# A change to a kernel

A Trainium2 kernel in raw Bass. Each change is traced through the code before it is run; then its result is given, and at the end why.

## The inputs

From the reference program:

~~~python
kernel_name = 'mk_conv_preact_d4_conv_nchw128_c5f77c'
~~~

The reference program's inputs, by name, type and shape:

~~~text
x: float32 [8, 128, 56, 56]
L0_conv_W_qkv: float32 [128, 384]
L0_conv_b_qkv: float32 [384]
L0_conv_lepe_w: float32 [128, 1, 3, 3]
L0_conv_lepe_b: float32 [128]
L0_conv_W_o: float32 [128, 128]
L0_conv_b_o: float32 [128]
L1_conv_gamma: float32 [128]
L1_conv_beta: float32 [128]
L1_conv_w_in: float32 [256, 128]
L1_conv_b_in: float32 [256]
L1_conv_w_ih: float32 [512, 256]
L1_conv_b_ih: float32 [512]
L1_conv_w_hh: float32 [512, 512]
L1_conv_b_hh: float32 [512]
L1_conv_w_out: float32 [128, 512]
L1_conv_b_out: float32 [128]
L2_conv_w3: float32 [128, 128, 3, 3]
L2_conv_w1: float32 [128, 128]
L2_conv_b: float32 [128, 128]
L3_conv_w1: float32 [128, 128, 3, 3]
L3_conv_w2: float32 [128, 128, 3, 3]
L3_conv_gamma1: float32 [128]
L3_conv_beta1: float32 [128]
L3_conv_mean1: float32 [128]
L3_conv_var1: float32 [128]
L3_conv_gamma2: float32 [128]
L3_conv_beta2: float32 [128]
L3_conv_mean2: float32 [128]
L3_conv_var2: float32 [128]
~~~

## The kernel

This version passes the check below. Parts that the changes do not touch are left out, as marked.

~~~python
import concourse.bass as bass
from concourse import mybir
from contextlib import ExitStack
# ... lines 4 to 9 stand in the diff
B, C, H, W = 8, 128, 56, 56
HW = H * W
ROWS = 8
BLK = ROWS * W
NBLK = H // ROWS
GROUP = 4
GN_EPS = 1e-5
NWIN = 7
WIN = H // NWIN
P2 = NWIN * NWIN
W2 = WIN * WIN
HEADS = 8
HD = C // HEADS
TOPK = 4
KEYS = TOPK * W2
PAIRS = HEADS // 2
QSCALE = float(C) ** -0.5
STRIP = 32
STRIPS = C // STRIP
STACK = 3 * STRIP
RIN, RH = 256, 512
NI, NH = RIN // 128, RH // 128
SEG = 16
L = HW // SEG
WARM = 56
COLS = B * SEG
HANDOVER_TOL = 2.0 ** -17
PM = L // 2
PW = WARM // 2
PA = PM + PW
STAT = L // NBLK
# ... lines 41 to 47 stand in the diff
    e.wait_ge(done, d0 + 1)
    e.tensor_tensor(tmp, v, r, ALU.mult).then_inc(done, 1)
    e.wait_ge(done, d0 + 2)
    e.tensor_tensor(tmp, tmp, r, ALU.mult).then_inc(done, 1)
    e.wait_ge(done, d0 + 3)
    e.tensor_scalar(tmp, tmp, -0.5, 1.5, ALU.mult, ALU.add).then_inc(done, 1)
    e.wait_ge(done, d0 + 4)
    e.tensor_tensor(r, r, tmp, ALU.mult).then_inc(done, 1)
    e.wait_ge(done, d0 + 5)
def rnn(nc, mk, a, X, bank, A, Bb, gn_tensor, gn_vector, gn_scalar, x1_dram, g_dram, s_gd, s_mvw, passed):
    CH = 2 * COLS
    with ExitStack() as ctx:
        sb, _, sem = mk(ctx)
        w_in = sb("w_in", [C, RIN])
        w_ih = sb("w_ih", [128, NI, RH])
        w_hh = sb("w_hh", [128, NH, RH])
        w_out = sb("w_out", [128, NH, C])
        vecs = sb("vecs", [C, 3])
        b_in = sb("b_in", [128, NI])
        bg = sb("bg", [128, 2, NH])
        ones = sb("ones", [128, 1])
        e1, e2, mu = sb("e1", [C, B]), sb("e2", [C, B]), sb("mu", [C, 4])
        A2 = sb("A2", [C, B, SEG])
        B2 = sb("B2", [C, B, SEG])
        mvp = sb("mvp", [C, B, 2])
        pin = [sb(f"w_in_{k}", [C, RIN], F32R) for k in ("hi", "lo")]
# ... lines 74 to 86 left out
        flag = sb("flag", [1, 1], U32)
# ... lines 88 to 108 left out
        def xcols(tok, k=2):
            return X[:, bass.ds(tok, COLS * L)].rearrange("p (c l) -> p l c", l=L)[:, 0:k, :]
# ... lines 111 to 149 left out
        def tensor_pair(pe, P, I, q, y=None, more=True, save=False, seeded=None):
# ... lines 151 to 154 left out
            if more:
# ... lines 156 to 181 left out
        def scalar_pair(act, P, I, q, Y=None, more=True, kept=False):
            state(act, P, q, 0, Y)
            if more:
# ... lines 185 to 188 left out
        def split_pair(pool, P, Y, q):
            pool.wait_ge(s_yd, Y + 1)
            for tt in range(2):
# ... lines 192 to 196 left out
                pool.tensor_tensor(hp[1][:, 2 * q + tt], h[:, 2 * q + tt], hp[0][:, 2 * q + tt].bitcast(F32),
                                   ALU.subtract).then_inc(s_sp, 1)
        def normalise(dve, I, q, tok):
# ... lines 200 to 209 left out
            dve.tensor_tensor(xp[1][:, q], xa[:], xp[0][:, q].bitcast(F32), ALU.subtract).then_inc(s_xa, 1)
        def shrink(dve, P, I, q):
            dve.wait_ge(s_inp, I + 2)
            dve.wait_ge(s_tz, I * 2 + 2)
            for i in range(NI):
                dve.scalar_tensor_tensor(inp[:, i, :], bank[4 + q][:, i * CH:(i + 1) * CH], b_in[:, i:i + 1],
                                         tz[:, q, i, :], ALU.add, ALU.subtract).then_inc(s_i32, 1)
# ... lines 217 to 220 left out
            dve.tensor_tensor(ip[1][:, q], inp[:], ip[0][:, q].bitcast(F32), ALU.subtract).then_inc(s_inp, 1)
# ... lines 222 to 225 left out
        def vector_pair(dve, P, I, q, tok, y=None, more=2):
            if more > 0:
# ... lines 228 to 230 left out
            if more > 1:
# ... lines 232 to 240 left out
        def first_tensor(pe):
            def body(k, y0, y1, more=True, save=False):
                tensor_pair(pe, k * 2, k * 2, 0, k * 2 - 1 - PW if y0 else None, True, save)
                tensor_pair(pe, k * 2 + 1, k * 2 + 1, 1, k * 2 - PW if y1 else None, more, save)
# ... lines 245 to 260 left out
        def again_tensor(pe, P0, I0, Y0, seeded):
            def body(k, y0, y1, more=True, seeded=None):
                tensor_pair(pe, k * 2 + P0, k * 2 + I0, 0, k * 2 + Y0 - 1 if y0 else None, True, False, seeded)
                tensor_pair(pe, k * 2 + P0 + 1, k * 2 + I0 + 1, 1, k * 2 + Y0 if y1 else None, more)
# ... lines 265 to 270 left out
        def first_scalar(act):
            def body(k, y, more=True, save=False, kept=False):
                for q in range(2):
# ... lines 274 to 276 left out
                    scalar_pair(act, P, P, q, P - PW if y else None, more or q == 0, kept and q == 1)
# ... lines 278 to 289 left out
        def again_scalar(act, P0, I0, Y0):
            def body(k, more=True):
                for q in range(2):
                    scalar_pair(act, k * 2 + P0 + q, k * 2 + I0 + q, q, k * 2 + Y0 + q, more or q == 0)
# ... lines 294 to 301 left out
        def piece_stats(dve, n, nth, piece, Y0):
            dve.wait_ge(s_yd, nth * (STAT // 2) + (Y0 + STAT // 2 + 2))
            passed(dve)
            dve.bn_stats(x2s[:, bass.ds((n * NBLK + piece) * 6, 6)],
                         X[:, bass.ds(n * HW + piece * STAT, HW)].rearrange("p (s l) -> p s l", l=L)[:, :, 0:STAT])\
# ... lines 307 to 385 left out
        with nc.Block() as block:
            @block.sync
            def _(sp):
# ... lines 389 to 392 left out
                with sp.Fori(0, WB) as k:
                    for q in range(2):
                        sp.wait_ge(s_gs, (k * 2 + q) * NH + NH)
                        passed(sp)
                        sp.dma_start(g_dram[bass.ds(k * 2 + q, 1)].rearrange("u p f -> (u p) f"),
# ... lines 398 to 402 left out
                with sp.Fori(1, WB) as k:
                    for q in range(2):
                        sp.wait_ge(s_sd, (k * 2 + q) * NH - NH)
                        passed(sp)
                        sp.dma_start(gst[:, q].rearrange("p m f -> p (m f)"),
                                     g_dram[bass.ds(k * 2 + q, 1)].rearrange("u p f -> (u p) f")).then_inc(s_gl[q], 16)
                sp.wait_ge(s_flag, 1)
                bad = sp.value_load(flag[0:1, 0:1], min_val=0, max_val=1)
                with sp.If(bad > 0):
# ... lines 412 to 419 left out
            def _(pool):
# ... lines 421 to 430 left out
                for n, (w, parts) in enumerate(((w_in, pin), (w_ih, pih), (w_out, pout))):
                    pool.wait_ge(s_wh, n + 1)
                    pool.tensor_tensor(parts[1][:], w[:], parts[0][:].bitcast(F32), ALU.subtract).then_inc(s_ws, 1)
# ... lines 434 to 438 left out
                with pool.If(bad > 0):
# ... lines 440 to 442 left out
            def _(act):
# ... lines 444 to 448 left out
                act.activation(mu[:, 2:3], mu[:, 1:2], ACT.Sqrt).then_inc(s_bnr, 1)
# ... lines 450 to 455 left out
                with act.If(bad > 0):
# ... lines 457 to 459 left out
            def _(dve):
# ... lines 461 to 469 left out
                link(dve.tensor_tensor(e1[:], A[:], mvi[:, :, 0], ALU.mult))
                link(dve.tensor_tensor(e1[:], e1[:], Bb[:], ALU.add))
                link(dve.tensor_reduce(mu[:, 0:1], e1[:], AXX, ALU.add))
                link(dve.tensor_scalar(mu[:, 0:1], mu[:, 0:1], 1.0 / B, None, ALU.mult))
                link(dve.tensor_scalar(e1[:], e1[:], mu[:, 0:1], None, ALU.subtract))
                link(dve.tensor_tensor(e1[:], e1[:], e1[:], ALU.mult))
                link(dve.tensor_tensor(e2[:], A[:], A[:], ALU.mult))
# ... lines 477 to 481 left out
                rsqrt_vector(dve, mu[:, 2:3], mu[:, 1:2], mu[:, 3:4], s_bn, n_bn[0])
                n_bn[0] += 5
                link(dve.tensor_tensor(mu[:, 2:3], mu[:, 2:3], vecs[:, 0:1], ALU.mult))
                link(dve.tensor_scalar(e1[:], A[:], mu[:, 2:3], None, ALU.mult))
                link(dve.tensor_scalar(e2[:], Bb[:], mu[:, 0:1], mu[:, 2:3], ALU.subtract, ALU.mult))
# ... lines 487 to 497 left out
                dve.tensor_tensor(d, h[:, 3].rearrange("p k c -> p (k c)"), mid[:].rearrange("p k c -> p (k c)"),
                                  ALU.subtract).then_inc(s_ver, 1)
# ... lines 500 to 509 left out
                with dve.If(bad > 0):
# ... lines 511 to 525 left out
            def _(pe):
# ... lines 527 to 536 left out
                with pe.If(bad > 0):
# ... lines 538 to 559 left out
def split_points(dve, raw, tmp, u_hi, u_lo, done, d0):
# ... lines 561 to 564 left out
    dve.wait_ge(done, d0 + 1)
    dve.tensor_scalar(even, even, 0.5, None, ALU.mult).then_inc(done, 1)
    dve.wait_ge(done, d0 + 2)
# ... lines 568 to 570 left out
    dve.wait_ge(done, d0 + 4)
    dve.tensor_copy(hi[:, :, 2:4, :], both).then_inc(done, 1)
    dve.wait_ge(done, d0 + 6)
    dve.tensor_tensor(lo[:, :, 0:2, :], w[:, :, 0:3:2, :], hi[:, :, 0:2, :].bitcast(F32), ALU.subtract).then_inc(done, 1)
    dve.tensor_tensor(lo[:, :, 2:4, :], both, hi[:, :, 2:4, :].bitcast(F32), ALU.subtract).then_inc(done, 1)
SPLIT_STEPS = 8
def masked_conv(nc, mk, a, X, bank, A, Bb, gn_tensor, gn_vector, gn_scalar, s_gd, s_bst, s_mvw, image_stats, passed):
    NQ = NRB * B
    with ExitStack() as ctx:
        sb, _, sem = mk(ctx)
# ... lines 581 to 598 left out
        with nc.Block() as block:
# ... lines 600 to 605 left out
            def _(pool):
                def lo(q):
                    for h in range(2):
                        pool.wait_ge(s_hi, 2 * q + h + 1)
                        pool.tensor_tensor(halves(v[:, q % 3, 1], h), halves(pts, h),
                                           halves(v[:, q % 3, 0], h).bitcast(F32), ALU.subtract).then_inc(s_lo, 1)
# ... lines 612 to 619 left out
            def _(act):
                gn_scalar(act, 1)
                act.wait_ge(s_gd, 2 * GN_DVE)
                def z_block(n, b):
                    if n >= 2:
                        act.wait_ge(s_pt, 2 * NRB * (n - 1))
                    act.activation(z[:, n % 2, 1 + b * RB:1 + (b + 1) * RB, 1:1 + W],
                                   xrows(n * NRB + b).rearrange("p (r c) -> p r c", c=W), ACT.Identity,
                                   bias=Bb[:, n:n + 1], scale=A[:, n:n + 1]).then_inc(s_z, 1)
# ... lines 629 to 648 left out
            def _(dve):
# ... lines 650 to 657 left out
                def points(q):
# ... lines 659 to 666 left out
                    dve.tensor_tensor(t[SLOT[0]], d[0], d[2], ALU.subtract)
                    dve.tensor_tensor(t[SLOT[3]], d[1], d[3], ALU.subtract).then_inc(s_pt, 1)
# ... lines 669 to 671 left out
                    dve.tensor_tensor(t[SLOT[2]], d[2], d[1], ALU.subtract).then_inc(s_pt, 1)
# ... lines 673 to 729 left out
def conv_pair(nc, mk, a, X, bank, A, Bb, gn_tensor, gn_vector, gn_scalar, xblk, passed, s_gd, out):
    NQ = 2 * NRB * B
    with ExitStack() as ctx:
        sb, _, sem = mk(ctx)
# ... lines 734 to 769 left out
        with nc.Block() as block:
# ... lines 771 to 783 left out
            def _(pool):
# ... lines 785 to 789 left out
                def lo(q):
                    for h in range(2):
                        pool.wait_ge(s_hi, 2 * q + h + 1)
                        pool.tensor_tensor(halves(v[:, q % 3, 1], h), halves(pts, h),
                                           halves(v[:, q % 3, 0], h).bitcast(F32), ALU.subtract).then_inc(s_lo, 1)
# ... lines 795 to 803 left out
            def _(act):
                gn_scalar(act, 2)
                act.wait_ge(s_k, 1)
                act.activation(root[:], tmp[:], ACT.Sqrt).then_inc(s_kr, 1)
                act.wait_ge(s_gd, 3 * GN_DVE)
                def z_block(n, b):
                    if n:
                        act.wait_ge(s_pt, 2 * (2 * NRB * (n - 1) + NRB))
                    act.activation(z[:, 1 + b * RB:1 + (b + 1) * RB, 1:1 + W],
                                   xrows(n, b).rearrange("p (r c) -> p r c", c=W), ACT.Identity,
                                   bias=Bb[:, n:n + 1], scale=A[:, n:n + 1]).then_inc(s_z, 1)
# ... lines 815 to 820 left out
                def first(q):
# ... lines 822 to 824 left out
                    if i:
                        act.activation(y[:, q % 2], xrows(n, b), ACT.Identity, bias=tb[:, n:n + 1], scale=A[:, n:n + 1])\
# ... lines 827 to 858 left out
            def _(dve):
# ... lines 860 to 863 left out
                rsqrt_vector(dve, root[:], tmp[:], sv[:], s_k, 1)
# ... lines 865 to 868 left out
                dve.tensor_tensor(tv[:], v4[:, :, 1], tmp[:], ALU.subtract).then_inc(s_k, 1)
                dve.wait_ge(s_k, 9)
                dve.tensor_scalar(tb[:], Bb[:], tv[:, 1:2], None, ALU.add).then_inc(s_k, 1)
                dve.tensor_scalar(diag[:], diag[:], sv[:, 1:2], None, ALU.mult).then_inc(s_dg, 1)
                def points(q):
# ... lines 874 to 881 left out
                    dve.tensor_tensor(t[SLOT[0]], d[0], d[2], ALU.subtract)
                    dve.tensor_tensor(t[SLOT[3]], d[1], d[3], ALU.subtract).then_inc(s_pt, 1)
# ... lines 884 to 886 left out
                    dve.tensor_tensor(t[SLOT[2]], d[2], d[1], ALU.subtract).then_inc(s_pt, 1)
# ... lines 888 to 959 left out
def program(nc, a, out, last_stage=4):
    root = ExitStack()
    with root:
# ... lines 963 to 967 left out
            def sem(n):
                return ctx.enter_context(nc.semaphore(n))
            return sb, ps, sem
        sb, psm, sem = mk(root)
# ... lines 972 to 980 left out
        bank = [psm(f"bank{i}", [128, 512]) for i in range(8)]
# ... lines 982 to 984 left out
        A = sb("A", [C, B])
        Bb = sb("Bb", [C, B])
# ... lines 987 to 1002 left out
        def gn_vector(e, g):
            d0 = GN_DVE * g
            e.wait_ge(s_mvw, B * (g + 1))
            e.wait_ge(s_gp, GN_PE * g + 1)
            e.tensor_copy(gm[:], bank[7][:, 0:B]).then_inc(s_gd, 1)
            e.wait_ge(s_gd, d0 + 1)
            e.tensor_tensor(gd[:], mv[:, :, 0], gm[:], ALU.subtract).then_inc(s_gd, 1)
            e.wait_ge(s_gd, d0 + 2)
            e.tensor_tensor(gv[:], gd[:], gd[:], ALU.mult).then_inc(s_gd, 1)
            e.wait_ge(s_gd, d0 + 3)
            e.tensor_tensor(gv[:], gv[:], mv[:, :, 1], ALU.add).then_inc(s_gd, 1)
            e.wait_ge(s_gp, GN_PE * g + 2)
            e.tensor_scalar(gv[:], bank[7][:, 0:B], GN_EPS, None, ALU.add).then_inc(s_gd, 1)
            e.wait_ge(s_root, g + 1)
            rsqrt_vector(e, A[:], gv[:], gd[:], s_gd, d0 + 5)
            e.scalar_tensor_tensor(Bb[:], gm[:], -1.0, A[:], ALU.mult, ALU.mult).then_inc(s_gd, 1)
            e.wait_ge(s_gd, d0 + 11)
        def gn_scalar(e, g):
            e.wait_ge(s_gd, GN_DVE * g + 5)
            e.activation(A[:], gv[:], ACT.Sqrt).then_inc(s_root, 1)
        def image_stats(e, n, done, stats=bn):
            e.wait_ge(s_bst, done + 1)
            passed(e)
            e.bn_aggr(mv1[:], stats[:].rearrange("p b s -> p (b s)")).then_inc(s_mv1, 1)
            e.wait_ge(s_mv1, done + 1)
            e.tensor_copy(mv[:, bass.ds(n, 1), :], mv1[:].unsqueeze(1)).then_inc(s_mvw, 1)
        def xblk(n, b):
            return X[:, bass.ds(n * HW + b * BLK, BLK)]
        with ExitStack() as c0:
# ... lines 1032 to 1038 stand in the diff
            s_w = sem("weights_loaded")
            s_padz = sem("pads_zero")
            s_xb = sem("xb_ready")
            s_pq, s_pk, s_pv, s_pV = sem("q_product"), sem("k_product"), sem("v_product"), sem("vtok_product")
            s_q, s_k, s_v, s_V = sem("q_ready"), sem("k_ready"), sem("v_ready"), sem("vtok_ready")
            s_rep = [sem(f"v_rows_stacked{i}") for i in range(2)]
            s_ve, s_vi = sem("v_edges_stored"), [sem("v_rows_stored_even"), sem("v_rows_stored_odd")]
            s_vst = [sem("v_stored_even"), sem("v_stored_odd")]
            s_qs, s_bq = sem("raw_window_sums"), sem("query_bias_ready")
            s_xs = sem("window_sums_scaled")
            s_wp, s_ws = sem("window_sums_product"), sem("window_sums_ready")
            s_lg = sem("logits_product")
            s_tk = sem("topk_steps")
            s_row = sem("routes_ready")
            s_kg, s_vg = sem("keys_gathered"), [sem(f"values_gathered{i}") for i in range(3)]
            s_S = sem("scores_product")
            s_mx, s_ex = sem("score_max"), sem("exp_done")
            s_rd, s_r3 = sem("first_reciprocals"), sem("last_reciprocal")
            s_nP, s_nF = sem("probs_normalised"), sem("first_probs_normalised")
            s_T, s_Tc = sem("probs_turned"), sem("turned_copied")
            s_O, s_o, s_om = sem("attended_product"), sem("attended_ready"), sem("attended_half")
            s_out, s_ev = sem("out_product"), sem("out_added")
            s_lp, s_le = sem("lepe_product"), sem("lepe_copied")
            s_cst, s_cp = sem("consts_ready"), sem("consts_product")
            s_bak = sem("x1_saved")
            w_qkv = sb("w_qkv", [C, 3 * C])
# ... lines 1065 to 1076 left out
            ident = sb("ident", [C, C])
            qT = sb("qT", [C, P2, 2 * W2])
            kT = sb("kT", [C, HW])
            oT = sb("oT", [C, 2, BLK])
            vpad = sb("vpad", [C, H + 2, W + 2])
            vrow = sb("v_rows", [STACK, 2, STRIPS, ROWS, W + 2])
            lp = sb("lepe", [C, 2, BLK])
            vst = sb("vst", [C, 2, 4, C])
            qs = sb("qs", [C, P2])
            ks = sb("ks", [C, P2])
            lg = sb("lg", [P2, P2])
            m8 = sb("m8", [P2, 8])
            ix = sb("ix", [P2, 8], U32)
            row = sb("row", [1, P2 * TOPK], U32)
            kg = sb("kg", [C, 2, KEYS])
            vg = sb("vg", [C, 3, 2, C])
            Pr = sb("Pr", [C, 2, PAIRS, KEYS])
            PT = sb("PT", [C, 2, PAIRS * 2 * C])
            xb = PT[:, 0, 0:2 * BLK].rearrange("p (s k) -> p s k", s=2)
            nmx = sb("nmx", [C, 2, PAIRS])
            den = sb("den", [C, 2, PAIRS])
            rden = sb("rden", [C, 2, PAIRS])
            oh = sb("oh", [C, W2])
            NW = 10
            STORED = 32
# ... lines 1102 to 1108 stand in the diff
                for h in range(2):
                    FILL_AT[NWIN * (b + 1) + 2 + h].append(("out", b, 0, h))
            for b in range(2, NBLK):
                for i, w in enumerate((4, 5, 6, 7, 8, 8) if b > 2 else (5, 6, 6, 7, 8, 8)):
                    FILL_AT[NWIN * (b - 2) + w].append(("lepe", b, i // 2, i % 2))
            COPY_AT = {NWIN * (b - 2) + 8: b for b in range(2, NBLK)}
            STACK_AT = {2: 2, 8: 3, 12: 4, 18: 5, 25: 6}
            def routes(e, w):
                return nc.values_load_multi_w_load_instructions(
                    row[0:1, bass.ds(w * TOPK, TOPK)], engines=[e.engine], min_val=0, max_val=P2 - 1,
                    skip_runtime_bounds_check_because="positions among P2 values")[1]
            def input_stats(dve, m, b):
                dve.bn_stats(bni[:, b, :], xblk(m, b)).then_inc(s_ib, 1)
            def input_aggregate(dve, m):
                dve.wait_ge(s_ib, m * NBLK + NBLK)
                passed(dve)
                dve.bn_aggr(mi, bni[:].rearrange("p b s -> p (b s)")).then_inc(s_ia, 1)
            def input_mean_tensor(pe, m):
# ... lines 1127 to 1156 stand in the diff
                return nc.s_assert_within(n + 1, 1, B - 1, skip_runtime_bounds_check_because="n < B - 1 here")
            def fetch(e, source, r, slot):
                e.dma_start(vg[64 * (r % 2):64 * (r % 2) + 64, slot, r // 2, :],
                            v_dram[bass.ds(source, 1)].rearrange("u k c -> (u k) c")).then_inc(s_vg[slot], 16)
            with nc.Block() as block:
                @block.sync
                def _(sp):
                    sp.dma_start(group4[:], a["group4"]).then_inc(s_w4, 16)
                    sp.dma_start(X[:, 0:HW], x_in[0]).then_inc(s_ldx[0], 16)
                    for dst, src in ((w_qkv[:], a["w_qkv"]), (w_o[:], a["w_o"]), (lw[:], a["lepe_w"]),
                                     (eye[:], a["eye"]),
                                     (vec[:, 0:3], a["b_qkv"]), (vec[:, 3:4], a["lepe_b"]), (vec[:, 4:5], a["b_o"]),
                                     (eo[:], a["even_odd"]),
                                     (ident[:], a["ident"]),
                                     (vec[:, 5:6], a["b_q"])):
                        sp.dma_start(dst, src, allow_slow_non_contiguous=True).then_inc(s_w, 16)
                    for n in range(1, B):
                        sp.dma_start(X[:, n * HW:(n + 1) * HW], x_in[n]).then_inc(s_ldx[min(n, 2)], 16)
                    sp.wait_ge(s_padz, BORDERS)
                    for edge in (0, H + 1):
                        sp.dma_start(v_img[:, edge], vpad[:, edge, :]).then_inc(s_ve, 16)
                    sp.wait_ge(s_ve, 32)
                    def rows_stored(n, k):
                        sp.wait_ge(s_vi[k % 2], n * (16 * (4 - k % 2)) + 16 * ((k + 2) // 2) + 16)
                        passed(sp)
# ... lines 1182 to 1185 left out
                    with sp.Fori(0, B) as n:
                        for b in range(NBLK):
# ... lines 1188 to 1205 left out
                            sp.dma_start(v_dram[bass.ds(n * P2 + b * NWIN, 6)].rearrange("(i u) k c -> (u k) i c", u=2),
                                         vst[:, b % 2, 0:3, :]).then_inc(s_vst[b % 2], 16)
                            sp.dma_start(v_dram[bass.ds(n * P2 + b * NWIN + 6, 1)].rearrange("u k c -> (u k) c"),
# ... lines 1209 to 1238 left out
                        sp.wait_ge(s_ev, n * NBLK + NBLK + 1)
                        passed(sp)
                        sp.dma_start(x1_dram[bass.ds(n, 1)].rearrange("u c k -> (u c) k"),
                                     X[:, bass.ds(n * HW, HW)]).then_inc(s_bak, 16)
                    sp.wait_ge(s_bak, 16 * B)
                @block.gpsimd
                def _(pool):
                    zero_border(pool, vpad[:].unsqueeze(1), s_padz)
                    for sm in (s_lp, s_xb, s_V, s_tk, s_kg, s_S, s_O, s_T, s_ev, s_nP, s_ex, s_o, s_Tc, s_mx):
# ... lines 1248 to 1257 left out
                    with pool.Fori(0, B) as n:
# ... lines 1259 to 1262 left out
                        def window(w, par):
                            pool.wait_ge(s_S, (n * P2 + w) * PAIRS)
                            passed(pool)
                            for r, i in enumerate(routes(pool, w)):
                                ins = pool.tensor_copy(kg[:, par, r * W2:(r + 1) * W2], kT[:, bass.ds(i * W2, W2)])
# ... lines 1268 to 1273 left out
                                .then_inc(s_nF, 1)
                        window(0, 0)
                        window(1, 1)
                        with pool.Fori(0, (P2 - 3) // 2) as k:
                            window(k * 2 + 2, 0)
                            norm_first(k * 2, 0)
                            window(k * 2 + 3, 1)
                            norm_first(k * 2 + 1, 1)
                        window(P2 - 1, 0)
                        norm_first(P2 - 3, 0)
                        norm_first(P2 - 2, 1)
                        norm_first(P2 - 1, 0)
                    pool.wait_ge(s_S, (B * P2 + 1) * PAIRS)
                @block.scalar
                def _(act):
                    def evac_act(act, n, b):
                        par = b % 2
                        act.wait_ge(s_pq, n * NBLK + b + 1)
                        act.wait_ge(s_S, n * P2 * PAIRS + PAIRS)
                        for i in range(2):
                            ins = act.activation(qT[:, b * NWIN:(b + 1) * NWIN, i * W2:(i + 1) * W2],
                                                 bank[4 * par][:, 0:BLK].rearrange("p (w k) -> p w k", k=W2), ACT.Identity,
                                                 bias=bq[:, i:i + 1], scale=eoq[:, i:i + 1])
                        ins.then_inc(s_q, 1)
                        act.wait_ge(s_pV, n * NBLK + b + 3)
                        act.wait_ge(s_vst[par], n * (STORED * (4 - par)) + STORED * (b // 2) + 16)
# ... lines 1300 to 1306 stand in the diff
                        act.wait_ge(s_id, n * IN_DVE + IN_DVE)
                        act.wait_ge(s_O, n * P2 + 3)
                        for b in range(NBLK):
                            act.wait_ge(s_pV, n * NBLK + b + 1)
                            xw = xblk(n, b).rearrange("p (r w c) -> p w r c", r=ROWS, c=WIN)
                            act.activation(xb[:, b % 2, :].rearrange("p (w r c) -> p w r c", r=ROWS, c=WIN), xw,
                                           ACT.Identity, bias=Bb[:, bass.ds(n, 1)], scale=A[:, bass.ds(n, 1)])\
                                .then_inc(s_xb, 1)
                            if b >= 1:
                                evac_act(act, n, b - 1)
                        evac_act(act, n, NBLK - 1)
                        def exps(w, par):
                            if not isinstance(w, int):
                                act.wait_ge(s_T, n * P2 + w)
                            for j in range(PAIRS):
                                act.wait_ge(s_mx, (n * P2 + w) * PAIRS + j + 2)
                                act.activation(Pr[:, par, j, :], bank[j][:, 0:KEYS], ACT.Exp,
                                               bias=nmx[:, par, j:j + 1], accum_out=den[:, par, j:j + 1])\
                                    .then_inc(s_ex, 1)
                        def turned(w, par):
                            act.wait_ge(s_T, n * P2 + w + 2)
                            act.wait_ge(s_O, n * P2 + w + 2)
                            for i in range(2):
                                act.activation(PT[:, par, i * 512:(i + 1) * 512], bank[4 + i][:], ACT.Copy)\
                                    .then_inc(s_Tc, 1)
                        def fourth(w, slot):
                            idx = routes(act, w)
                            fetch(act, idx[TOPK - 1] + n * P2, TOPK - 1, slot)
                        act.wait_ge(s_o, n * P2 + 1)
                        def first_lepe(b):
                            act.wait_ge(s_lp, n * NBLK + b + 2)
                            act.activation(by_row(lp[:, b, :]), bank[7 - b][:, 0:BLK], ACT.Copy).then_inc(s_le, 1)
                        first_lepe(0)
                        act.wait_ge(s_vst[0], n * (STORED * 4) + STORED * 4 + 16)
                        passed(act)
                        act.wait_ge(s_vst[1], n * (STORED * 3) + STORED * 3 + 16)
                        passed(act)
                        act.wait_ge(s_row, n * 16 + 32)
                        passed(act)
                        fourth(0, 0)
                        act.wait_ge(s_T, n * P2 + 1)
                        exps(0, 0)
                        first_lepe(1)
                        with act.Fori(0, (P2 - 1) // 6) as k:
                            for i in range(6):
                                exps(k * 6 + i + 1, (i + 1) % 2)
# ... lines 1353 to 1360 stand in the diff
                    for b in range(NBLK):
                        input_stats(dve, 0, b)
                    input_aggregate(dve, 0)
                    dve.wait_ge(s_w, 16 * NW)
                    dve.tensor_scalar(eoq[:], eo[:], QSCALE, None, ALU.mult).then_inc(s_cst, 1)
                    dve.tensor_scalar(b64[:], vec[:, 0:2], float(W2), None, ALU.mult).then_inc(s_cst, 1)
                    dve.tensor_tensor(w_tap[:], eye[:].unsqueeze(1).to_broadcast([STACK, 3 * STRIPS, STRIP]),
                                      lw[:].unsqueeze(2).to_broadcast([STACK, 3 * STRIPS, STRIP]), ALU.mult).then_inc(s_cst, 1)
                    dve.wait_ge(s_cst, 1)
# ... lines 1370 to 1376 stand in the diff
                    dve.wait_ge(s_cst, 5)
                    dve.wait_ge(s_padz, BORDERS)
                    def image(n, more):
                        for b in range(NBLK):
                            par = b % 2
                            for k in SUMS_AT.get(b, ()):
                                dve.tensor_reduce(xraw[:, k * NWIN:(k + 1) * NWIN],
                                                  xblk(n, k).rearrange("p (r w c) -> p w r c", r=ROWS, c=WIN),
                                                  mybir.AxisListType.XY, ALU.add).then_inc(s_qs, 1)
                            if b == SUMS_BLOCK - 1:
                                dve.wait_ge(s_id, n * IN_DVE + IN_DVE)
                                dve.tensor_scalar(B64[:], Bb[:, bass.ds(n, 1)], float(W2), None, ALU.mult).then_inc(s_xs, 1)
                                dve.wait_ge(s_xs, n * 2 + 1)
                                dve.wait_ge(s_qs, (n + 1) * NBLK)
                                dve.tensor_scalar(xsum[:], xraw[:], A[:, bass.ds(n, 1)], B64[:, 0:1], ALU.mult, ALU.add)\
                                    .then_inc(s_xs, 1)
                            dve.wait_ge(s_pk, n * NBLK + b + 1)
                            if b == 0:
                                dve.wait_ge(s_kg, n * P2 + 1)
                            dve.tensor_scalar(kT[:, b * BLK:(b + 1) * BLK], bank[4 * par + 1][:, 0:BLK], vec[:, 1:2],
                                              None, ALU.add).then_inc(s_k, 1)
                            dve.wait_ge(s_pv, n * NBLK + b + 1)
                            if b == SUMS_BLOCK:
                                for i, sums in enumerate((qs, ks)):
                                    dve.wait_ge(s_wp, n * 2 + 2)
# ... lines 1402 to 1418 left out
                            if more:
                                if b == 0:
                                    dve.wait_ge(s_ldx[1], 16)
                                input_stats(dve, following(n), b)
# ... lines 1423 to 1425 left out
                                dve.tensor_reduce(nmx[:, par, j:j + 1], bank[j][:, 0:KEYS], AXX, ALU.max, negate=True)\
                                    .then_inc(s_mx, 1)
                        def add_out(b):
                            dve.wait_ge(s_out, n * NBLK + b + 1)
                            dve.scalar_tensor_tensor(xblk(n, b), bank[7][:, 0:BLK], cb[:, 1:2], xblk(n, b), ALU.add, ALU.add)\
                                .then_inc(s_ev, 1)
                        def copy_lepe(b):
                            dve.wait_ge(s_lp, n * NBLK + b + 2)
                            dve.wait_ge(s_o, n * P2 + (b - 1) * NWIN + 1)
                            dve.tensor_copy(by_row(lp[:, b % 2, :]), bank[7][:, 0:BLK]).then_inc(s_le, 1)
                        def out_stats(b):
                            dve.wait_ge(s_ev, n * NBLK + b + 2)
                            passed(dve)
                            return dve.bn_stats(bn[:, b, :], xblk(n, b))
                        def second(w):
                            dve.wait_ge(s_om, n * P2 + w + 1)
                            at = slice(w % NWIN * W2, (w % NWIN + 1) * W2)
                            dve.scalar_tensor_tensor(oT[:, w // NWIN % 2, at], bank[6][:, W2:2 * W2], eo[:, 1:2],
                                                     oh[:], ALU.mult, ALU.add).then_inc(s_o, 1)
                        def attended(w):
                            dve.wait_ge(s_O, n * P2 + w + 4)
                            dve.wait_ge(s_o, n * P2 + w + 1)
                            if w % NWIN == 0:
                                dve.wait_ge(s_le, n * NBLK + w // NWIN + 1)
                            at = slice(w % NWIN * W2, (w % NWIN + 1) * W2)
# ... lines 1451 to 1456 stand in the diff
                                copy_lepe(COPY_AT[w])
                            if b >= 0 and lag == ADD_LAG:
# ... lines 1459 to 1471 stand in the diff
                            dve.wait_ge(s_r3, n * P2 + w + 1)
                            dve.tensor_scalar(Pr[:, par, 3, :], Pr[:, par, 3, :], rden[:, par, 3:4], None, ALU.mult)\
                                .then_inc(s_nP, 1)
                        for w in range(P2):
                            par = w % 2
                            maxes(w, par)
                            if w >= 1:
# ... lines 1479 to 1492 stand in the diff
                        dve.wait_ge(s_mvw, n + 1)
                    with dve.Fori(0, B - 1) as n:
                        image(n, True)
                    image(B - 1, False)
                @block.tensor
                def _(pe):
                    pe.wait_ge(s_w4, 16)
                    input_mean_tensor(pe, 0)
                    input_var_tensor(pe, 0)
                    pe.wait_ge(s_cst, 4)
                    pe.matmul(bank[1][:, 0:1], w_o[:], cb[:, 0:1], start=True, stop=True).then_inc(s_cp, 1)
                    pe.wait_ge(s_cst, 5)
                    pe.wait_ge(s_padz, BORDERS)
                    def image(n, more):
                        for b in range(NBLK):
                            if b == 0:
                                pe.wait_ge(s_ex, n * P2 * PAIRS + 1)
                            if b == 1:
                                pe.wait_ge(s_Tc, n * P2 * 2 + 1)
                                pe.wait_ge(s_o, n * P2 + 1)
                                pe.wait_ge(s_ev, n * NBLK + 1)
                            par = b % 2
                            xs = xb[:, par, :]
                            bq, bk, bv, bV = bank[4 * par:4 * par + 4]
                            pe.wait_ge(s_xb, n * NBLK + b + 2)
# ... lines 1518 to 1553 left out
                        def out(b, h):
                            if h == 0:
                                pe.wait_ge(s_o, n * P2 + (b + 1) * NWIN + 1)
                                if b + 2 < NBLK:
                                    pe.wait_ge(s_le, n * NBLK + b + 3)
                                else:
                                    pe.wait_ge(s_ev, n * NBLK + b + 1)
# ... lines 1561 to 1591 left out
                                for c in range(2):
                                    ins = pe.matmul(bank[6][32 * j:32 * j + 32, 0:C],
                                                    vg[:, slot, c, 32 * j:32 * j + 32],
                                                    PT[:, par, (2 * j + c) * C:(2 * j + c + 1) * C],
                                                    start=(c == 0), stop=(c == 1))
                            ins.then_inc(s_O, 1)
                        pe.wait_ge(s_v, n * NBLK + NBLK)
                        pe.wait_ge(s_V, n * NBLK + NBLK + 1)
                        scores(0, 0)
                        pe.wait_ge(s_tk, n * 3 + 2)
                        for i in range(6):
                            lepe(1, i // 2, i % 2, bank[6])
                        scores(1, 1)
                        turn(0, 0)
                        def fill(w):
                            for what, b, dx, h in FILL_AT[w]:
                                if what == "out":
                                    if more and b == NBLK - 2 and h == 0:
                                        pe.wait_ge(s_id, following(n) * IN_DVE + 4)
                                    out(b, h)
                                else:
                                    if dx == 0 and h == 0:
                                        if b == 2:
                                            pe.wait_ge(s_le, n * NBLK + 2)
                                        else:
# ... lines 1617 to 1623 stand in the diff
                                    input_var_tensor(pe, following(n))
                        for w in range(2, P2):
                            scores(w, w % 2)
                            fill(w)
                            attend(w - 2, w % 2, (w - 2) % 3, (w - 2) // 3)
                            turn(w - 1, (w + 1) % 2)
                        attend(P2 - 2, 1, (P2 - 2) % 3, (P2 - 2) // 3)
                        turn(P2 - 1, 0)
                        attend(P2 - 1, 0, (P2 - 1) % 3, (P2 - 1) // 3)
                        out(NBLK - 1, 0)
                        out(NBLK - 1, 1)
                    with pe.Fori(0, B - 1) as n:
                        image(n, True)
                    image(B - 1, False)
        if last_stage > 1:
            rnn(nc, mk, {**a, "_mv": mv}, X, bank, A, Bb, gn_tensor, gn_vector, gn_scalar, x1_dram, g_dram, s_gd, s_mvw, passed)
        if last_stage > 2:
            masked_conv(nc, mk, a, X, bank, A, Bb, gn_tensor, gn_vector, gn_scalar, s_gd, s_bst, s_mvw, image_stats, passed)
        if last_stage > 3:
            conv_pair(nc, mk, a, X, bank, A, Bb, gn_tensor, gn_vector, gn_scalar, xblk, passed, s_gd, out)
        else:
            with nc.semaphore("stored") as s_st, nc.Block() as block:
                @block.sync
                def _(sp):
                    sp.dma_start(out.rearrange("n c h w -> c n (h w)"),
# ... lines 1649 to 1706 left out
~~~

## The check

Each version is built for the chip and then run in the instruction-level simulator with its race detector on. The run must end, and the outputs must be finite and agree with the reference within bounds. A version can fail by a data race, a semaphore race, a deadlock, NaN or inf, wrong values, a read of memory that it has not written, or a refusal by the build. The simulator fills memory that was never written with NaN and refuses most reads of bytes that still belong to an earlier tile.

## Change 1, to the kernel above

~~~diff
--- before.py
+++ after.py
@@ -4,6 +4,7 @@
 F32 = mybir.dt.float32
 F32R = mybir.dt.float32r
 U32 = mybir.dt.uint32
+I32 = mybir.dt.int32
 ACT = mybir.ActivationFunctionType
 ALU = mybir.AluOpType
 AXX = mybir.AxisListType.X
@@ -41,7 +42,7 @@
 BN_EPS = 1e-5
 BN_STEPS = 23
 GN_DVE, GN_PE = 11, 2
-IN_DVE = 12
+IN_DVE = 16
 def rsqrt_vector(e, r, v, tmp, done, d0):
     e.wait_ge(done, d0)
     e.reciprocal(r, r).then_inc(done, 1)
@@ -1032,7 +1033,7 @@
             sb, _, sem = mk(c0)
             s_ldx = [sem("first_image_loaded"), sem("second_image_loaded"), sem("images_loaded")]
             s_ib, s_ia = sem("input_block_stats"), sem("input_aggregated")
-            s_id, s_ip, s_ir = sem("input_norm_vector"), sem("input_norm_tensor"), sem("input_norm_root")
+            s_id, s_ip = sem("input_norm_vector"), sem("input_norm_tensor")
             bni, inorm = sb("bn_in", [C, NBLK, 6]), sb("input_norm", [C, 6])
             mi = inorm[:, 0:2]
             im, iv, ir, it = (inorm[:, i:i + 1] for i in range(2, 6))
@@ -1102,7 +1103,7 @@
             SUMS_AT = {0: (0, 1), 1: (2, 3), 2: (4, 5), 3: (6,)}
             SUMS_BLOCK, LOGITS_BLOCK = 4, 5
             ADD_LAG = 3
-            MEAN_AT, VAR_AT = 39, 41
+            MEAN_AT, VAR_AT = 40, 42
             HALF = BLK // 2
             FILL_AT = {w: [] for w in range(P2)}
             for b in range(NBLK - 1):
@@ -1127,30 +1128,37 @@
                 pe.wait_ge(s_ia, m + 1)
                 pe.matmul(bank[7][:, 0:1], group4[:], mi[:, 0:1], start=True, stop=True).then_inc(s_ip, 1)
             def input_mean(dve, m):
-                d0 = m * IN_DVE
                 dve.wait_ge(s_ip, m * 2 + 1)
                 dve.tensor_copy(im, bank[7][:, 0:1]).then_inc(s_id, 1)
-                dve.wait_ge(s_id, d0 + 1)
-                dve.tensor_tensor(it, mi[:, 0:1], im, ALU.subtract).then_inc(s_id, 1)
-                dve.wait_ge(s_id, d0 + 2)
-                dve.scalar_tensor_tensor(iv, it, it, mi[:, 1:2], ALU.mult, ALU.add).then_inc(s_id, 1)
+                dve.tensor_scalar(it, bank[7][:, 0:1], mi[:, 0:1], None, ALU.subtract).then_inc(s_id, 1)
+            def input_square(dve, m):
+                dve.wait_ge(s_id, m * IN_DVE + 2)
+                dve.tensor_scalar(iv, it, it, mi[:, 1:2], ALU.mult, ALU.add).then_inc(s_id, 1)
             def input_var_tensor(pe, m):
                 pe.wait_ge(s_id, m * IN_DVE + 3)
                 pe.matmul(bank[7][:, 0:1], group4[:], iv, start=True, stop=True).then_inc(s_ip, 1)
             def input_var(dve, m):
                 dve.wait_ge(s_ip, m * 2 + 2)
                 dve.tensor_scalar(iv, bank[7][:, 0:1], GN_EPS, None, ALU.add).then_inc(s_id, 1)
-            def input_root(act, m):
-                act.wait_ge(s_id, m * IN_DVE + 4)
-                act.activation(ir, iv, ACT.Sqrt).then_inc(s_ir, 1)
+            def input_guess(dve, m):
+                dve.wait_ge(s_id, m * IN_DVE + 4)
+                dve.tensor_scalar(ir.bitcast(U32), iv.bitcast(U32), 1, None, ALU.logical_shift_right).then_inc(s_id, 1)
+                dve.wait_ge(s_id, m * IN_DVE + 5)
+                dve.tensor_scalar(ir.bitcast(I32), ir.bitcast(U32), -1.0, float(0x5f3759df), ALU.mult, ALU.add).then_inc(s_id, 1)
+            def input_step(dve, m, i):
+                d0 = m * IN_DVE + 6 + 3 * i
+                dve.wait_ge(s_id, d0)
+                dve.tensor_scalar(it, iv, ir, ir, ALU.mult, ALU.mult).then_inc(s_id, 1)
+                dve.wait_ge(s_id, d0 + 1)
+                dve.tensor_scalar(it, it, -0.5, 1.5, ALU.mult, ALU.add).then_inc(s_id, 1)
+                if i < 2:
+                    dve.wait_ge(s_id, d0 + 2)
+                    dve.tensor_scalar(ir, ir, it, None, ALU.mult).then_inc(s_id, 1)
             def input_scale(dve, m):
-                d0 = m * IN_DVE
-                dve.wait_ge(s_ir, m + 1)
-                rsqrt_vector(dve, ir, iv, it, s_id, d0 + 4)
-                dve.scalar_tensor_tensor(it, im, -1.0, ir, ALU.mult, ALU.mult).then_inc(s_id, 1)
-                dve.tensor_copy(A[:, bass.ds(m, 1)], ir).then_inc(s_id, 1)
-                dve.wait_ge(s_id, d0 + 11)
-                dve.tensor_copy(Bb[:, bass.ds(m, 1)], it).then_inc(s_id, 1)
+                dve.wait_ge(s_id, m * IN_DVE + 14)
+                dve.tensor_scalar(A[:, bass.ds(m, 1)], it, ir, None, ALU.mult).then_inc(s_id, 1)
+                dve.wait_ge(s_id, m * IN_DVE + 15)
+                dve.tensor_scalar(Bb[:, bass.ds(m, 1)], im, A[:, bass.ds(m, 1)], -1.0, ALU.mult, ALU.mult).then_inc(s_id, 1)
             def by_row(t):
                 return t.rearrange("p (w r c) -> p r w c", r=ROWS, c=WIN)
             def following(n):
@@ -1300,7 +1308,6 @@
                         act.activation(vst[:, par, 0:3, :], bank[4 * par + 3][:, 0:384].rearrange("p (i c) -> p i c", c=C),
                                        ACT.Copy)
                         act.activation(vst[0:64, par, 3, :], bank[4 * par + 3][0:64, 384:512], ACT.Copy).then_inc(s_V, 1)
-                    input_root(act, 0)
                     act.wait_ge(s_cst, 4)
                     act.wait_ge(s_bq, 1)
                     with act.Fori(0, B) as n:
@@ -1353,8 +1360,6 @@
                                 turned(k * 6 + i, i % 2)
                                 fourth(k * 6 + i + 1, (i + 1) % 3)
                         turned(P2 - 1, 0)
-                        with act.If(n < B - 1):
-                            input_root(act, following(n))
                 @block.vector
                 def _(dve):
                     dve.wait_ge(s_ldx[0], 16)
@@ -1370,7 +1375,11 @@
                     dve.tensor_scalar(bq[:], eoq[:], vec[:, 5:6], None, ALU.mult).then_inc(s_bq, 1)
                     dve.tensor_tensor(cb[:, 0:1], vec[:, 2:3], vec[:, 3:4], ALU.add).then_inc(s_cst, 1)
                     input_mean(dve, 0)
+                    input_square(dve, 0)
                     input_var(dve, 0)
+                    input_guess(dve, 0)
+                    for i in range(3):
+                        input_step(dve, 0, i)
                     input_scale(dve, 0)
                     dve.wait_ge(s_cp, 1)
                     dve.tensor_tensor(cb[:, 1:2], bank[1][:, 0:1], vec[:, 4:5], ALU.add).then_inc(s_cst, 1)
@@ -1451,6 +1460,22 @@
                             dve.scalar_tensor_tensor(oh[:], bank[6][:, 0:W2], eo[:, 0:1], lp[:, w // NWIN % 2, at],
                                                      ALU.mult, ALU.add).then_inc(s_om, 1)
                             second(w)
+                        def small(w):
+                            if more and w == NWIN - 1:
+                                dve.wait_ge(s_ldx[2], 16 * (B - 2))
+                                input_aggregate(dve, following(n))
+                            if more and w == MEAN_AT:
+                                input_mean(dve, following(n))
+                            if more and w == MEAN_AT + 1:
+                                input_square(dve, following(n))
+                            if more and w == VAR_AT:
+                                input_var(dve, following(n))
+                            if more and w == VAR_AT + 1:
+                                input_guess(dve, following(n))
+                            if more and 0 <= w - VAR_AT - 2 < 3:
+                                input_step(dve, following(n), w - VAR_AT - 2)
+                            if more and w == VAR_AT + 5:
+                                input_scale(dve, following(n))
                         def between(w):
                             b, lag = divmod(w - NWIN, NWIN)
                             if w in COPY_AT:
@@ -1459,13 +1484,6 @@
                                 add_out(b)
                             if b >= 0 and lag == ADD_LAG + 1:
                                 out_stats(b)
-                            if more and w == NWIN - 1:
-                                dve.wait_ge(s_ldx[2], 16 * (B - 2))
-                                input_aggregate(dve, following(n))
-                            if more and w == MEAN_AT:
-                                input_mean(dve, following(n))
-                            if more and w == VAR_AT:
-                                input_var(dve, following(n))
                         def finish(w, par):
                             dve.wait_ge(s_ex, (n * P2 + w) * PAIRS + 5)
                             dve.reciprocal(rden[:, par, 3:4], den[:, par, 3:4]).then_inc(s_r3, 1)
@@ -1479,14 +1497,13 @@
                                 finish(w - 1, 1 - par)
                             if w >= 2:
                                 attended(w - 2)
+                            small(w)
                             dve.wait_ge(s_ex, (n * P2 + w) * PAIRS + 4)
                             dve.reciprocal(rden[:, par, 0:3], den[:, par, 0:3]).then_inc(s_rd, 1)
                             between(w)
                         finish(P2 - 1, 0)
                         attended(P2 - 2)
                         attended(P2 - 1)
-                        if more:
-                            input_scale(dve, following(n))
                         add_out(NBLK - 1)
                         out_stats(NBLK - 1).then_inc(s_bst, 1)
                         image_stats(dve, n, n)
@@ -1617,7 +1634,7 @@
                                             pe.wait_ge(s_ev, n * NBLK + b - 1)
                                     lepe(b, dx, h, bank[7])
                             if more and w in (MEAN_AT, VAR_AT):
-                                pe.wait_ge(s_ev, n * NBLK + (w - NWIN) // NWIN + 2)
+                                pe.wait_ge(s_ev, n * NBLK + (MEAN_AT - NWIN) // NWIN + 2)
                                 if w == MEAN_AT:
                                     input_mean_tensor(pe, following(n))
                                 else:
~~~

### Trace

1. Hunks, in order.
- `I32` is added as a dtype name.
- `IN_DVE` goes from 12 to 16, the stride of `s_id` per image.
- Semaphore `s_ir` is dropped.
- `MEAN_AT, VAR_AT` go from 39, 41 to 40, 42, for PE and DVE alike.
- The input-norm helpers are rewritten over `im, iv, ir, it`, `mi`, bank[7] column 0, `A` and `Bb`. `input_root` disappears, and the square root becomes a bit-level guess with three Newton steps.
- Both ACT calls of `input_root` go.
- The DVE prologue calls the new helpers for image 0.
- `small(w)` takes over the input-norm work and runs before the `s_ex` wait. `between(w)` loses it, and the final `input_scale` goes.
- The PE wait before both matmuls uses `(MEAN_AT - NWIN) // NWIN + 2`.

2. Count of `s_id`, image 0. Mean gives 1 and 2, square 3, var 4, guess 5 and 6. Step 0 (`d0` = 6) gives 7, 8, 9; step 1 (`d0` = 9) gives 10, 11, 12; step 2 (`d0` = 12) gives 13, 14, since `if i < 2` omits the third. Scale gives 15 and 16, so the total equals `IN_DVE`. Image 7 ends at 128. All increments come from DVE instructions, and the Trainium skill's TensorE page calls VectorE's queue strict FIFO.

3. Is every value waited for before it is read, given that the skill's VectorE page warns that the DRAIN does not make a same-engine read-after-write safe?
- `input_mean` issues two instructions with no wait between them. The second reads bank[7] and `mi` and writes `it`; it does not read `im`. `mi` was written by `bn_aggr`, whose completion PE awaited (`s_ia, m + 1`) before the matmul raised `s_ip`.
- Square reads `it` after +2. Guess reads `iv` after +4 and `ir` after +5. Step 0 reads `ir` after +6, then `it` after +7, then both after +8. Step 1 starts after +9, step 2 after +12.
- `A` reads `it` after +14, and `ir` was last written at +12. `Bb` reads `A` after +15 and `im` from +1.
Each read has its own wait.

4. Overwrites on the next image: could `im` or `it` be rewritten while the old `A` or `Bb` still reads? At `b == SUMS_BLOCK - 1` DVE executes `dve.wait_ge(s_id, n * IN_DVE + IN_DVE)`, which covers all 16 steps of image n before image n+1's norm begins. `iv` read by the variance matmul is released by `s_ip, m * 2 + 2` before `input_var` rewrites it.

5. Arithmetic. `it` is group mean minus channel mean, the opposite sign from before, but only `it * it + mi[:, 1:2]` uses it. The guess takes the bits of `iv`, shifts right by 1, and computes `-x + 0x5f3759df` in fp32. The constant is about 1.6e9, where fp32 spacing is 128; the results lie near 1e9. An error of some hundred in the bit pattern is about 1e-5 relative, tiny beside the guess's own 3.4 %. Newton then takes 3.4 % to about 1.7e-3, 4e-6 and below fp32 resolution. Steps 0 and 1 update `ir`; the third multiplication is `A = it * ir`. `Bb = im * A * -1`, as before. No wrong value appears.

6. Operand legality. The shift has uint32 input and output, which the skill describes as exact on the 32-bit lane. The second guess instruction reads uint32 and writes int32 at the same 4-byte address through the fp32 ALU, whose integer operands are converted. `it, iv, ir, ir` uses two fp32 pointer scalars, sharing a dtype as required. The mean subtraction has one PSUM tensor and an SBUF pointer scalar. A dynamic pointer `A[:, bass.ds(m, 1)]` has the same form as in the `xsum` line. How the builder encodes the integer immediate 1 is not stated.

7. Who owns bank[7] around windows 40 to 44? `FILL_AT` for out: b=4 at 37 and 38, b=5 at 44 and 45. Lepe b=6 runs at 32 to 36, copied at 36. `add_out(4)` falls where w-7 = 31, lag 3, so w = 38. With `s_ev` starting one ahead, it makes `s_ev` n*7+6. The PE wait is n*7 + (40-7)//7 + 2 = n*7+6, for both 40 and 42. With the old expression, w = 42 would have asked for n*7+7, `add_out(5)` at w = 45; the changed line removes that cycle. The variance matmul then waits for +3, which implies both mean reads of bank[7] are complete. `out(5, 0)` at 44 waits for +4, the variance read. Bank[7] is handed over in order each time.

8. Does `small` waiting earlier make a cycle? DVE at w = 40: `maxes(40)`, `finish(39)`, `attended(38)`, then `s_ip`. PE at w = 40: `scores(40)`, `fill(40)`, `attend(38)`, so `attended(38)` already needs work later than the mean matmul. `fill(40)` needs `add_out(4)` from DVE's w = 38. At 42, `fill(42)` needs +3 from `small(41)`, which follows `attended(39)`, from PE's own w = 41. No loop closes.

9. Last trips. Guess is at 43, steps at 44, 45, 46, scale at 47; w reaches 48, so all run. They are under `more`, absent for image 7. In the prologue PE issues mean and variance matmuls, the second waiting for 3, which `input_square(dve, 0)` provides after the mean. `small(6)` retains the `s_ldx[2]` wait of 96, from loads issued before sync's loop.

10. Removed blocks. ACT loses its wait for +4 and DVE its wait for `s_ir`. ACT still waits for `n * IN_DVE + IN_DVE` before reading `A` and `Bb`. The old `s_ir` wait also placed DVE's image end after ACT's `turned(48)`. Is that order needed and now lost? `add_out(6)` waits for PE's last out, which waits on `s_o` for every attended window, hence on `attend(48)`, the consumer of the turned probabilities; the wait inside `attend` is left out. The final image never had the `s_ir` wait at its end, yet has the same tail.

11. Early writes of `A` and `Bb` at w = 47: column n+1 is written while image n uses only column n, on ACT through `bass.ds(n, 1)` and on DVE for `xsum`. The columns are disjoint.

12. Weighing. No fault was found in counts, bank ownership or order. The riskiest new access is the variance matmul into bank[7] at window 42, closed by the n*7+6 wait with `s_id` at +3 and by the +4 wait before `out(5, 0)`. Some doubt remains over the builder's treatment of the integer guess. The forecast is a pass.

Verdict before the run: it passes the check (chance of passing: 84 in 100).

### Result

The version passed the check. It also gave the right result on a Trainium2 chip.

## Why change 1 passed

A near version deadlocked:

~~~text
DeadlockException: Deadlock detected!
simulate(): machine quiescent with 5 timeline(s) still parked — deadlock:
  Core 0: PE waits for DVE, DVE waits for PE.
  The program has branches, so an instruction said to be still to come may never run.
  Core 0: PE is stuck at I-23058 (FusedRegOps, just before kernel.py:1139): out_added (Sem158) is 6 and must be >= 7. DVE I-3486 (TensorScalarPtr, kernel.py:1439) adds 1 on each pass of its loop, and DVE is stuck in that loop at I-4591; 13 more instructions would add to it.
[cut]
~~~

From that version to this one:

~~~diff
--- before.py
+++ after.py
@@ -1635,5 +1635,5 @@
                                     lepe(b, dx, h, bank[7])
                             if more and w in (MEAN_AT, VAR_AT):
-                                pe.wait_ge(s_ev, n * NBLK + (w - NWIN) // NWIN + 2)
+                                pe.wait_ge(s_ev, n * NBLK + (MEAN_AT - NWIN) // NWIN + 2)
                                 if w == MEAN_AT:
                                     input_mean_tensor(pe, following(n))
~~~

The easiest place to break was the variance matmul's wait, because `VAR_AT` moved from 41 to 42. With `NWIN` = 7, (42 - 7) // 7 is 5, where 41 gave 4. `(w - NWIN) // NWIN + 2` would therefore ask for n\*7 + 7 at window 42, but `(MEAN_AT - NWIN) // NWIN + 2` asks for n\*7 + 6 at both windows.

The last increment before that point comes from `add_out(4)`, at w = 38. `add_out(5)` comes only at w = 45.

The near version's message shows this cycle: PE is stuck with `out_added` at 6 "and must be >= 7", and the increment it needs comes from DVE, itself stuck. PE stops in `fill(42)`, ahead of `attend(40)`. DVE at w = 42 likely waits in `attended(40)`, and could not get past `input_var` either; the printed part of the message does not name its wait.

In the kernel before the change, windows 39 and 41 both gave 6. Six is also enough for bank[7]: `add_out(4)` has read it, and `out(5, 0)` at window 44 waits for `s_id` +4.

The deciding rule comes from the code: a wait may not ask for an increment that DVE issues only after work that needs this PE instruction. The message confirms it.

The trace in hindsight. The forecast was right. Step 7 decided it: it worked out n\*7+6 against n\*7+7 and named the cycle that the near version met. Its "`s_ev` starting one ahead" rests on seeding lines that are left out; the message's value of 6, five `add_out` calls plus one, agrees with it. Step 10 leaned on a left-out wait inside `attend`. Step 6 left open how the builder encodes the integer immediate 1, and step 12 kept a doubt about the integer guess; the passing check and the right result on the chip settle both for this version.

To carry over. When a window constant moves and a semaphore threshold is computed from it by integer division, recompute the threshold at the new window and find which increments the other engine can have issued by then.
